# A change to a kernel

A Trainium2 kernel in raw Bass. Each change is traced through the code before it is run; then its result is given, and at the end why.

## The inputs

From the reference program:

~~~python
kernel_name = 'mk_gnn_preln_d1_gnn_r64_d209f4'
_drawn_inputs = setup_inputs
def setup_inputs(seed: int=0):
    np.random.seed(seed)
    _w = jnp.asarray
    def _rec_inputs():
        import jax
        import jax.numpy as jnp
        _gk = jax.random.key(seed)
        x = -0.0001126 + 1 * jax.random.normal(jax.random.fold_in(_gk, 1), (50000, 256), jnp.float32)
        src = jax.random.randint(jax.random.fold_in(_gk, 2), (12500,), 0, 50000, jnp.int32)
        dst = jax.random.randint(jax.random.fold_in(_gk, 3), (12500,), 0, 50000, jnp.int32)
        _o = jnp.argsort(dst, stable=True)
        src = src[_o]
        dst = dst[_o]
        edge_type_8 = jax.random.randint(jax.random.fold_in(_gk, 12), (12500,), 0, 8, jnp.int32)
        return (x, src, dst, edge_type_8)
    x, src, dst, edge_type_8 = _rec_inputs()
    def _L0_gnn_setup():
        import jax, jax.numpy as jnp
        import numpy as np
        N = 30000
        E = 9375
        FIN = 256
        FOUT = 256
        R = 8
        key = jax.random.key(seed)
        ks = jax.random.split(key, 6)
        x = jax.random.normal(ks[0], (N, FIN), dtype=jnp.float32)
        W = jax.random.normal(ks[1], (R, FIN, FOUT), dtype=jnp.float32) * (1.0 / np.sqrt(FIN))
        W_root = jax.random.normal(ks[2], (FIN, FOUT), dtype=jnp.float32) * (1.0 / np.sqrt(FIN))
        bias = jax.random.normal(ks[3], (FOUT,), dtype=jnp.float32) * 0.01
        edge_index = jax.random.randint(ks[4], (2, E), 0, N, dtype=jnp.int64)
        edge_type = jax.random.randint(ks[5], (E,), 0, R, dtype=jnp.int64)
        return {'x': x, 'W': W, 'W_root': W_root, 'bias': bias, 'edge_index': edge_index, 'edge_type': edge_type}
    _L0_gnn_all = _L0_gnn_setup()
    _L0_gnn_in = {k: v for k, v in _L0_gnn_all.items() if k in ('W', 'W_root', 'bias')}
    del _L0_gnn_all
    return {'x': x, 'src': src, 'dst': dst, 'edge_type_8': edge_type_8, 'L0_gnn_W': _L0_gnn_in['W'], 'L0_gnn_W_root': _L0_gnn_in['W_root'], 'L0_gnn_bias': _L0_gnn_in['bias']}
def setup_inputs(seed=0):
    import zlib
    import numpy as np
    out = dict(_drawn_inputs(seed))
    spreads = {}
    factors = {'L0_gnn_bias': 8.0}
    for name, (base, spread) in spreads.items():
        noise = np.random.default_rng([zlib.crc32(name.encode()), seed]).standard_normal(out[name].shape)
        drawn = base * np.exp(spread * noise) if base else spread * noise
        out[name] = jnp.asarray(drawn.astype(out[name].dtype))
    for name, factor in factors.items():
        out[name] = (out[name] * factor).astype(out[name].dtype)
    return out
~~~

## The kernel

This version passes the check below. Parts that the changes do not touch are left out, as marked.

~~~python
from contextlib import ExitStack
import concourse.bass as bass
from concourse import mybir
F32 = mybir.dt.float32
F32R = mybir.dt.float32r
BF16 = mybir.dt.bfloat16
I32 = mybir.dt.int32
ALU = mybir.AluOpType
ACT = mybir.ActivationFunctionType
AX_X = mybir.AxisListType.X
P = 128
UNROLL = 4
DENSE, PAIRS = 4, 2
SLOTS = 4
EDGE = 4
PACK = 2 * EDGE
TYPE_BITS = 3
BIG = 1 << 20
EPS = 1e-05
SORT_BLOCKS = 10
SORT, LINK, MSG, BRIDGE, AGG, ROOT = range(6)
EDGES = (MSG, AGG)
SPLIT = {MSG: (2, 5), BRIDGE: (0, 1), AGG: (0, 1, 2, 3, 4, 5), ROOT: (0, 1)}
ORDERS = {MSG: ((None, 0), (None, 1), (0, None), (None, 2), (None, 3), (1, None)),
          AGG: ((0, None), (None, 0), (None, 1), (1, None), (None, 2), (None, 3))}
ROWS_ONLY = ((0, None), (1, None))
def cdiv(a, b):
    return -(-a // b)
def wait(eng, sem, value):
    if not isinstance(value, int) or value > 0:
        eng.wait_ge(sem, value)
class Plan:
    def __init__(self, n, f, e, r):
        self.N, self.F, self.E, self.R = n, f, e, r
        self.GROUP = P * DENSE
        self.STEPS = cdiv(n, self.GROUP)
        self.BLOCK = P - 1
        self.FULL = cdiv(e, self.BLOCK)
        self.BLOCKS = cdiv(self.FULL, EDGE) * EDGE
        self.TILES = cdiv((e + r * (P - 1)) // P, EDGE) * EDGE
        assert self.BLOCKS % SORT_BLOCKS == 0
        lengths = [self.BLOCKS // SORT_BLOCKS, 4, self.TILES // EDGE, 3, self.BLOCKS // EDGE]
        lengths.append(self.STEPS - sum(lengths))
        assert min(lengths) > 0
        self.first = [sum(lengths[:k]) for k in range(len(lengths) + 1)]
        self.split0 = [sum(n * self.splits(k) for k, n in enumerate(lengths[:kind])) for kind in range(len(lengths))]
        self.job0 = [sum(n * self.jobs_in(k) for k, n in enumerate(lengths[:kind])) for kind in range(len(lengths))]
    def kind(self, s):
        return max(k for k in (SORT, LINK, MSG, BRIDGE, AGG, ROOT) if self.first[k] <= s)
    def jobs_in(self, kind):
        return EDGE + PAIRS if kind in EDGES else PAIRS
    def splits(self, kind, before=EDGE + PAIRS):
        return sum(pos < before for pos in SPLIT.get(kind, ()))
    def count(self, slot, kinds, before):
        return sum(1 for s in range(before) if s % UNROLL == slot and self.kind(s) in kinds)
class Step:
    def __init__(self, plan, base, turn=None):
        self.plan, self.base, self.turn = plan, base, turn
        self.slot = base % UNROLL
        self.kind = plan.kind(base)
        self.next_kind = plan.kind(base + 1)
    def lin(self, a, c):
        return a * self.base + c if self.turn is None else self.turn * (a * UNROLL) + (a * self.base + c)
    def nth(self, a=1, c=0):
        return self.lin(a, c - a * self.plan.first[self.kind])
    def use(self, scale, c, kinds=range(6)):
        n = self.plan.count(self.slot, kinds, self.base)
        return scale * n + c if self.turn is None else self.turn * scale + (scale * n + c)
    def jobs(self):
        order = ORDERS.get(self.kind, ROWS_ONLY)
        first = Step(self.plan, self.base)
        return [(pos, pair, edge, first.job(pos) % SLOTS) for pos, (pair, edge) in enumerate(order)]
    def job(self, pos, c=0):
        return self.nth(self.plan.jobs_in(self.kind), self.plan.job0[self.kind] + pos + c)
    def last_job(self, c=0):
        return self.job(self.plan.jobs_in(self.kind) - 1, c)
    def is_split(self, pos):
        return pos in SPLIT.get(self.kind, ())
    def nth_split(self, pos, c=0):
        return self.nth(self.plan.splits(self.kind), self.plan.split0[self.kind] + self.plan.splits(self.kind, pos) + c)
    def scaled_early(self):
        return self.base > 0 and self.plan.kind(self.base - 1) in EDGES
    def back(self, pos, k):
        st = self
        while pos < k:
            if st.turn is None and st.base == 0:
                return None
            st, pos = st.after(-1), pos + len(st.after(-1).jobs())
        return st, pos - k
    def tiles(self):
        return DENSE + EDGE if self.kind in EDGES else DENSE
    def pairs(self):
        return self.tiles() // 2
    def after(self, k):
        return Step(self.plan, self.base + k, self.turn)
def run_steps(eng, plan, body, ends=None):
    for a, b in zip(plan.first[:-1], plan.first[1:]):
        if b <= (ends or plan.STEPS):
            head = a + UNROLL
            turns = (min(b, plan.STEPS - 1) - UNROLL - head) // UNROLL
            if turns < 2:
                head, turns = b, 0
            for s in range(a, head):
                body(Step(plan, s))
            if turns:
                with eng.Fori(0, turns) as turn:
                    for c in range(UNROLL):
                        body(Step(plan, head + c, turn))
            for s in range(head + UNROLL * turns, b):
                body(Step(plan, s))
def build(nc, x, src, dst, etype, W, W_root, bias, out):
    N, F = x.shape
    R = W.shape[0]
    E = src.shape[0]
    KC = F // P
    pl = Plan(N, F, E, R)
    BLOCK, BLOCKS, TILES, STEPS = pl.BLOCK, pl.BLOCKS, pl.TILES, pl.STEPS
    MSG0, AGG0, ROOT0 = (pl.first[k] for k in (MSG, AGG, ROOT))
    SORT_RING = 2 * SORT_BLOCKS
    COLS = TILES + BLOCKS
    TEVEN = cdiv(TILES, PACK) * PACK
    LASTROW = N - pl.GROUP
    PAD = N + 10000
    assert F == 2 * P and PAD + 1 < (1 << 16) and TILES <= P and BLOCKS <= P
    ctx = ExitStack()
    with ctx:
        def sb(name, shape, dt=F32):
            return ctx.enter_context(nc.sbuf_tensor(name, shape, dt))
        early = ExitStack()
        def pre(name, shape, dt=F32):
            return early.enter_context(nc.sbuf_tensor(name, shape, dt))
        def ps(name, shape, dt=F32):
            return ctx.enter_context(nc.psum_tensor(name, shape, dt))
        def sem(name):
            return ctx.enter_context(nc.semaphore(name))
        msgs = nc.dram_tensor("msgs", [TILES * P, F], F32, kind="Internal").ap()
        dsts = nc.dram_tensor("dsts", [BLOCKS, P], F32, kind="Internal").ap()
# ... lines 138 to 164 left out
        hT = [whole.enter_context(nc.sbuf_tensor(f"hT{v}", [P, 2 * KC, P], F32)) for v in range(SLOTS)]
# ... lines 166 to 171 left out
        iota_f = pre("iota_f", [P, P])
# ... lines 173 to 196 left out
        rowpf = pre("rowpf", [BLOCKS, 2, P])
        cols_ = pre("cols_", [P, BLOCKS])
        colk = pre("colk", [P, BLOCKS])
        coll = pre("coll", [P, BLOCKS])
        colq = pre("colq", [P, BLOCKS])
        lanes = pre("lanes", [P, SORT_RING, P])
        tiles2 = pre("tiles2", [P, SORT_RING, 2, TEVEN])
        keyc = pre("keyc", [P, TILES])
        keyr = pre("keyr", [TILES, P])
# ... lines 206 to 211 left out
        carryc = pre("carryc", [TILES, 2])
        begun = pre("begun", [1, R - 1, TILES])
        tile_type = pre("tile_type", [1, TEVEN])
        packs = pre("packs", [1, 3, TEVEN // 2])
        need = pre("need", [1, 2, BLOCKS])
        early.close()
        orow = sb("orow", [P, pl.FULL, F])
        psT = [ps(f"psT{v}", [P, 2 * KC, P]) for v in range(2)]
        psO = [ps(f"psO{v}", [P, 2, F]) for v in range(SLOTS)]
        psR = ps("psR", [P, 512])
        psP = ps("psP", [P, 512])
        turned_rows = (psP, psR)
        s_wr = sem("s_wr")
        s_w = sem("s_w")
        s_brows = sem("s_brows")
        rows_made = sem("rows_made")
        s_bias = sem("s_bias")
        s_list = sem("s_list")
        s_fill = sem("s_fill")
        s_pool = sem("s_pool")
        s_c = sem("s_c")
        s_pp = sem("s_pp")
        s_pv = sem("s_pv")
        s_lane = sem("s_lane")
        s_tile = sem("s_tile")
        s_perm = sem("s_perm")
        s_gidx = sem("s_gidx")
        s_types = sem("s_types")
        s_need = sem("s_need")
        s_eps = sem("s_eps")
        x_in = [sem(f"x_in{u}") for u in range(UNROLL)]
        x_out = [sem(f"x_out{u}") for u in range(UNROLL)]
        g_in = [sem(f"g_in{u}") for u in range(UNROLL)]
        m_in = [sem(f"m_in{u}") for u in range(UNROLL)]
        m_out = [sem(f"m_out{u}") for u in range(UNROLL)]
        fetches = sem("fetches")
        stats = sem("stats")
        std_ready = sem("std_ready")
        inv_ready = sem("inv_ready")
        nm_ready = sem("nm_ready")
        ln_ready = sem("ln_ready")
        normed = sem("normed")
        turned = sem("turned")
        hT_ready = sem("hT_ready")
        hb_ready = sem("hb_ready")
        wa_ready = sem("wa_ready")
        wb_ready = sem("wb_ready")
        prods = sem("prods")
        fin = sem("fin")
# ... lines 261 to 268 left out
        def node_rows(t, st):
            if st.turn is None:
                r0 = min(st.base * pl.GROUP, LASTROW)
                v = t[r0:r0 + pl.GROUP, :]
            else:
                v = t[bass.ds(st.lin(pl.GROUP, 0), pl.GROUP), :]
            return v.rearrange("(p j) f -> p (j f)", p=P)
        def flat(t):
            return t[:, :, :].rearrange("p a b -> p (a b)")
        @block.sync
        def _(sp):
            LAST = pl.FULL - 1
            TAIL = E - (BLOCK * LAST - 1)
# ... lines 282 to 304 left out
            def spread_dst(st):
                block = dsts[bass.ds(st.nth(EDGE), EDGE), :].rearrange("k e -> (k e)").rearrange("(a c) -> a c", a=1)
                sp.dma_start(smat[st.slot % 2][:, :, :].rearrange("p k e -> p (k e)"),
                             block.broadcast_to([P, EDGE * P])).then_inc(d_in[st.slot], 16)
            def relay(st):
                sp.wait_ge(x_out[st.slot], st.use(16, 16))
                sp.sem_inc(rows_out, 1)
# ... lines 312 to 337 left out
        def _(pool):
# ... lines 339 to 354 left out
            chain = [0]
            def link(ins):
                chain[0] += 1
                ins.then_inc(s_brows, 1)
                pool.wait_ge(s_brows, chain[0])
            G = nc.gpsimd
# ... lines 361 to 378 left out
            for b in range(BLOCKS):
                wait(pool, s_perm, b - SORT_RING + 1)
                nc.gpsimd.tensor_scalar(lanes[:, b % SORT_RING, :], iota_f[:, :], coll[:, b:b + 1], None,
                                        ALU.is_equal).then_inc(s_lane, 1)
            def gather_x(st):
                for k in range(EDGE):
                    c = st.nth(EDGE, k if st.kind == MSG else TILES + k)
                    nc.gpsimd.indirect_dma_start(
                        out=xg[st.slot][:, k, :], out_offset=None, in_=x[:, :],
                        in_offset=bass.IndirectOffsetOnAxis(ap=gidx[:, c:c + 1], axis=0)).then_inc(g_in[st.slot], 16)
            def gather_m(st):
                for k in range(EDGE):
                    c = st.nth(EDGE, k)
                    nc.gpsimd.indirect_dma_start(
                        out=mbuf[st.slot][:, k, :], out_offset=None, in_=msgs[:, :],
                        in_offset=bass.IndirectOffsetOnAxis(ap=midx[:, c:c + 1], axis=0)).then_inc(m_in[st.slot], 16)
# ... lines 395 to 397 left out
            for s in range(MSG0, ROOT0):
# ... lines 399 to 403 left out
                if s + 1 == pl.first[BRIDGE]:
                    for u in range(UNROLL):
                        pool.wait_ge(m_out[u], 16 * pl.count(u, (MSG,), STEPS))
                    pool.sem_inc(fetches, 1)
                    for t in range(AGG0, AGG0 + UNROLL):
# ... lines 409 to 423 left out
        def _(act):
            act.wait_ge(s_eps, 1)
            def deviations(st):
                n = st.tiles()
                act.wait_ge(stats, st.lin(1, 1))
                nc.scalar.activation(std[st.slot % 2][:, 0:n], raw[st.slot % 2][:, 0:n, 2], ACT.Sqrt, scale=1.0 / F,
                                     bias=eps[:, 0:1]).then_inc(std_ready, 1)
            def norm(st, j):
                pos, pair, edge, v = j
                u = st.slot
                if pos == 0:
                    act.wait_ge(ln_ready, st.lin(1, 1))
                wait(act, turned, st.job(pos, 1 - SLOTS))
                if pair is None:
                    t = DENSE + edge
                    ins = nc.scalar.activation(h[v][:, 0, :], xg[u][:, edge, :], ACT.Relu,
                                               scale=rstd[u][:, t:t + 1], bias=nmean[u][:, t:t + 1])
                else:
                    for c in range(2):
                        t = 2 * pair + c
                        ins = nc.scalar.activation(h[v][:, c, :], xin[u][:, t, :], ACT.Relu,
                                                   scale=rstd[u][:, t:t + 1], bias=nmean[u][:, t:t + 1])
                ins.then_inc(normed, 1)
            def evacuate(st, j):
                pos, pair, edge, v = j
                act.wait_ge(turned, st.job(pos, 1))
                wait(act, prods, st.job(pos, 1 - SLOTS))
                n = KC if pair is None else 2 * KC
                into = hT_a if st.is_split(pos) else hT
                nc.scalar.activation(into[v][:, 0:n, :], psT[v % 2][:, 0:n, :], ACT.Copy).then_inc(hT_ready, 1)
            def carry_on(st, j):
                pos, pair, edge, v = j
                if st.kind != AGG or pair is not None or (st.turn is None and st.base == ROOT0 - 1 and edge == EDGE - 1):
                    return
                nxt = st if edge + 1 < EDGE else st.after(1)
                k = (edge + 1) % EDGE
                if k == 0:
                    act.wait_ge(m_in[nxt.slot], nxt.use(16 * EDGE, 16 * EDGE, (AGG,)))
                act.wait_ge(prods, st.job(pos, 1))
                nc.scalar.activation(mbuf[nxt.slot][0:1, k, :], psO[v][0:1, 0, :], ACT.Copy).then_inc(carry, 1)
# ... lines 464 to 490 left out
        def _(dve):
            chain = [0]
            def link(ins):
                chain[0] += 1
                ins.then_inc(s_c, 1)
                dve.wait_ge(s_c, chain[0])
            V = nc.vector
            pe_done = [0]
            def from_pe():
                pe_done[0] += 1
                dve.wait_ge(s_pp, pe_done[0])
            def to_pe(ins):
                ins.then_inc(s_pv, 1)
            def bn(st, pairs):
                u = st.slot
                for q in pairs:
                    if q == 0:
                        dve.wait_ge(x_in[u], st.use(16, 16))
                    if q == DENSE // 2:
                        dve.wait_ge(g_in[u], st.use(16 * EDGE, 16 * EDGE, EDGES))
                    rows2 = xin[u][:, 2 * q:2 * q + 2, :] if q < DENSE // 2 else xg[u][:, 2 * q - DENSE:2 * q - DENSE + 2, :]
                    ins = V.bn_stats(raw[st.slot % 2][:, 2 * q:2 * q + 2, :].rearrange("p t c -> p (t c)"),
                                     rows2.rearrange("p t f -> p f t"))
                if q == st.pairs() - 1:
                    ins.then_inc(stats, 1)
            def scales(st):
                u, n = st.slot, st.tiles()
                dve.wait_ge(std_ready, st.lin(1, 1))
                V.reciprocal(rstd[u][:, 0:n], std[u % 2][:, 0:n]).then_inc(inv_ready, 1)
                dve.wait_ge(inv_ready, st.lin(1, 1))
                ins = V.scalar_tensor_tensor(out=nmean[u][:, 0:n], in0=raw[u % 2][:, 0:n, 1], scalar=-1.0,
                                             in1=rstd[u][:, 0:n], op0=ALU.mult, op1=ALU.mult)
                if st.kind == AGG:
                    ins.then_inc(nm_ready, 1)
                    dve.wait_ge(nm_ready, st.nth(1, 1))
                    V.memset(rstd[u][0:1, DENSE:DENSE + EDGE], 0.0)
                    ins = V.memset(nmean[u][0:1, DENSE:DENSE + EDGE], 0.0)
                ins.then_inc(ln_ready, 1)
            def statistics(s):
                bn(Step(pl, s), range(DENSE // 2))
            dve.wait_ge(s_pool, 9)
            link(V.tensor_copy(iota_f[:, :], iota_i[:, :]))
            link(V.tensor_copy(types[:, :], types_i[:, :]))
            dve.wait_ge(s_list, 16 * 9)
            link(V.tensor_copy(rowd[:, :], rowd_i[:, :]))
            link(V.tensor_copy(rows[:, :], rows_i[:, :]))
            link(V.tensor_copy(rowt[:, :], rowt_i[:, :]))
            link(V.tensor_copy(rowe[:, :], rowd[:, 0:P]))
            link(V.tensor_copy(rowe[:, 0:1], rowd[:, P - 1:P]))
            dve.sem_inc(s_dst, 1)
            link(V.tensor_tensor(rowx[:, :], rowd[:, 0:P], rowd[:, 1:P + 1], ALU.is_equal))
            link(V.scalar_tensor_tensor(out=rowo[:, :], in0=rowx[:, :], scalar=float(BIG), in1=rowd[:, 0:P],
                                        op0=ALU.mult, op1=ALU.add))
            link(V.memset(rowo[:, 0:1], float(BIG)))
            link(V.tensor_scalar(rowg[:, :], rowd[:, 0:P], float(N - 1), None, ALU.min))
            link(V.scalar_tensor_tensor(out=rowk[:, :], in0=rowt[:, :], scalar=65536.0, in1=rowd[:, 0:P],
                                        op0=ALU.mult, op1=ALU.add))
            link(V.tensor_scalar(rowk[:, :], rowk[:, :], 1.0, None, ALU.add))
            tb = rowt[:, 1:P].rearrange("b (a j) -> b a j", a=1).broadcast_to([BLOCKS, R, BLOCK])
            yb = types[0:BLOCKS, :].rearrange("b (r a) -> b r a", a=1).broadcast_to([BLOCKS, R, BLOCK])
            link(V.tensor_tensor(onehot[:, :, :], tb, yb, ALU.is_equal))
            link(V.tensor_tensor_scan(flat(rank), flat(notfirst), flat(onehot), 0.0, ALU.mult, ALU.add))
            rowtot = total[0:BLOCKS, 0, :]
            to_pe(V.tensor_copy(rowtot, rank[:, :, BLOCK - 1]))
# ... lines 555 to 560 left out
            link(V.tensor_copy(total[:, 2, :], total_i[:, 1, :]))
            link(V.tensor_tensor_scan(total[:, 3, :], ones[:, 0:R], total[:, 2, :], 0.0, ALU.mult, ALU.add))
            link(V.tensor_tensor(total[:, 4, :], total[:, 3, :], total[:, 2, :], ALU.subtract))
            link(V.scalar_tensor_tensor(out=total[0:BLOCKS, 5, :], in0=total[0:BLOCKS, 4, :], scalar=float(P),
                                        in1=psP[0:BLOCKS, 0:R], op0=ALU.mult, op1=ALU.add))
            link(V.tensor_scalar(total[0:BLOCKS, 5, :], total[0:BLOCKS, 5, :], -1.0, None, ALU.add))
            ob = total[0:BLOCKS, 5, :].rearrange("b (r a) -> b r a", a=1).broadcast_to([BLOCKS, R, BLOCK])
            for s in range(2):
                scales(Step(pl, s))
            link(V.tensor_tensor(rank[:, :, :], rank[:, :, :], ob, ALU.add))
            link(V.tensor_tensor(rank[:, :, :], rank[:, :, :], onehot[:, :, :], ALU.mult))
            link(V.memset(rowp[:, 0:1], 0.0))
            link(V.tensor_reduce(rowp[:, 1:P], rank[:, :, :].rearrange("b r j -> b j r"), AX_X, ALU.add))
            link(V.tensor_copy(rowp_i[:, 0, :], rowp[:, :]))
            link(V.tensor_scalar(rowp_i[:, 1, :], rowp_i[:, 0, :], P - 1, None, ALU.bitwise_and))
            link(V.tensor_scalar(rowp_i[:, 2, :], rowp_i[:, 0, :], 7, None, ALU.arith_shift_right))
            link(V.tensor_copy(rowpf[:, 0, :], rowp_i[:, 1, :]))
            link(V.tensor_copy(rowpf[:, 1, :], rowp_i[:, 2, :]))
            link(V.tensor_scalar(rowx[:, :], rowt[:, :], float(R), float(BIG), ALU.is_ge, ALU.mult))
            link(V.tensor_tensor(rowpf[:, 1, :], rowpf[:, 1, :], rowx[:, :], ALU.add))
            link(V.memset(rowpf[:, 1, 0:1], float(BIG)))
            for i, (row, col) in enumerate(((rowd, cold), (rows, cols_), (rowk, colk),
                                            (rowpf[:, 0, :], coll), (rowpf[:, 1, :], colq),
                                            (rowg, gidx[:, TILES:COLS]), (rowp, midx), (rowo, oidx))):
                if i == 0:
                    to_pe(V.tensor_copy(rank[0:1, 0, 0:1], rowd[0:1, 0:1]))
                from_pe()
                V.tensor_copy(col if i == 5 else col[:, :], turned_rows[i % 2][:, 0:BLOCKS]).then_inc(s_pv, 1)
            def one_hot_tiles(b):
                wait(dve, s_perm, b - SORT_RING + 1)
                for c, val in enumerate((cols_, colk)):
                    ins = V.tensor_scalar(tiles2[:, b % SORT_RING, c, :], iota_f[:, 0:TEVEN], colq[:, b:b + 1],
                                          val[:, b:b + 1], ALU.is_equal, ALU.mult)
                ins.then_inc(s_tile, 1)
            def take_keys():
                dve.wait_ge(s_perm, BLOCKS)
                V.tensor_copy(gidx[:, 0:TILES], psR[:, 0:TILES]).then_inc(s_gidx, 1)
                to_pe(V.tensor_copy(keyc[:, :], psR[:, TEVEN:TEVEN + TILES]))
                qb = iota_f[0:1, 0:TILES].rearrange("a (r q) -> a r q", r=1).broadcast_to([1, R - 1, TILES])
                eb = total[0:1, 3, 0:R - 1].rearrange("a (r q) -> a r q", q=1).broadcast_to([1, R - 1, TILES])
                link(V.tensor_tensor(begun[:, :, :], qb, eb, ALU.is_ge))
                link(V.memset(tile_type[:, :], 0.0))
                link(V.tensor_reduce(tile_type[:, 0:TILES], begun[:, :, :].rearrange("a r q -> a q r"), AX_X, ALU.add))
                low, n, bits = tile_type, TEVEN, TYPE_BITS
                for i in range(3):
                    n, into = n // 2, packs[:, i, 0:n // 2]
                    two = low[:, 0:2 * n].rearrange("a (q t) -> a t q", t=2)
                    link(V.scalar_tensor_tensor(out=into, in0=two[:, 1, :], scalar=float(1 << bits), in1=two[:, 0, :],
                                                op0=ALU.mult, op1=ALU.add))
                    low, bits = into, 2 * bits
                V.tensor_copy(packs_i[:, :], low).then_inc(s_types, 1)
            def run_lengths():
                from_pe()
                link(V.tensor_copy(keyr[:, :], psP[0:TILES, 0:P]))
                link(V.memset(same[:, :], 0.0))
                link(V.tensor_tensor(same[:, 1:P], keyr[:, 1:P], keyr[:, 0:P - 1], ALU.is_equal))
                link(V.tensor_tensor_scan(runf[:, :], same[:, 0:P], ones[0:TILES, :], 0.0, ALU.mult, ALU.add))
                link(V.tensor_scalar(gate[:, :], same[:, 1:P + 1], -1.0, 1.0, ALU.mult, ALU.add))
                link(V.tensor_tensor(gate[:, :], gate[:, :], runf[:, :], ALU.mult))
                link(V.tensor_tensor_scan(runt[:, ::-1], same[:, P:0:-1], gate[:, ::-1], 0.0, ALU.mult, ALU.add))
                to_pe(V.tensor_copy(same[:, 0:1], same[:, 0:1]))
            def join_runs():
# ... lines 623 to 625 left out
                T = TILES
                lr = link_row
                link(V.memset(lr[:, :, :], 0.0))
                joined, whole, fa, fc, fwd, bwd = (lr[:, c, :] for c in range(6))
                link(V.tensor_tensor(joined[:, 1:T], hk[:, 1:T], tk[:, 0:T - 1], ALU.is_equal))
                link(V.tensor_tensor(whole[:, 0:T], hk, tk, ALU.is_equal))
                link(V.tensor_tensor(fa[:, 1:T], joined[:, 1:T], whole[:, 0:T - 1], ALU.mult))
                link(V.tensor_tensor(fc[:, 1:T], joined[:, 1:T], ft[:, 0:T - 1], ALU.mult))
                link(V.tensor_tensor_scan(fwd[:, 0:T], fa[:, 0:T], fc[:, 0:T], 0.0, ALU.mult, ALU.add))
                link(V.tensor_tensor(fa[:, 0:T - 1], joined[:, 1:T], whole[:, 1:T], ALU.mult))
                link(V.tensor_tensor(fc[:, 0:T - 1], joined[:, 1:T], th[:, 1:T], ALU.mult))
                link(V.memset(fa[:, T - 1:T], 0.0))
                link(V.memset(fc[:, T - 1:T], 0.0))
                link(V.tensor_tensor_scan(bwd[:, 0:T][:, ::-1], fa[:, 0:T][:, ::-1], fc[:, 0:T][:, ::-1], 0.0,
                                          ALU.mult, ALU.add))
                to_pe(V.tensor_copy(tile_type[:, :], tile_type[:, :]))
            def run_weights():
                from_pe()
                link(V.tensor_copy(carryc[:, :], psP[0:TILES, 0:2]))
                for key_col, c in ((0, 0), (P - 1, 1)):
                    link(V.tensor_scalar(gate[:, :], keyr[:, :], keyr[:, key_col:key_col + 1], carryc[:, c:c + 1],
                                         ALU.is_equal, ALU.mult))
                    link(V.tensor_tensor(runt[:, :], runt[:, :], gate[:, :], ALU.add))
                link(V.tensor_scalar(runt[:, :], runt[:, :], 1.0, None, ALU.max))
                to_pe(V.reciprocal(runf[:, :], runt[:, :]))
            def take_weights():
                from_pe()
                link(V.tensor_copy(wcol[:, :], psP[:, 0:TILES]))
            def steps_needed():
                from_pe()
                link(V.tensor_copy(need[:, 0, :], psP[0:1, 0:BLOCKS]))
                link(V.tensor_copy(need_i[:, 0, :], need[:, 0, :]))
                link(V.tensor_scalar(need_i[:, 1, :], need_i[:, 0, :], 9, None, ALU.arith_shift_right))
                link(V.tensor_scalar(need[:, 0, :], need[:, 0, :], float(LASTROW), None, ALU.is_ge))
                link(V.tensor_copy(need[:, 1, :], need_i[:, 1, :]))
                link(V.tensor_tensor(need[:, 1, :], need[:, 1, :], need[:, 0, :], ALU.add))
                link(V.tensor_scalar(need[:, 1, :], need[:, 1, :], 1.0, float(STEPS), ALU.add, ALU.min))
                V.tensor_copy(need_i[:, 1, :], need[:, 1, :]).then_inc(s_need, 1)
            links = (take_keys, run_lengths, join_runs, run_weights)
            def select(st):
                u = st.slot
                dve.wait_ge(d_in[u], st.use(16, 16, (AGG,)))
                d = cold[:, bass.ds(st.nth(EDGE), EDGE)].rearrange("p (k a) -> p k a", a=1).broadcast_to([P, EDGE, P])
                V.tensor_tensor(smat[u % 2][:, :, :], smat[u % 2][:, :, :], d,
                                ALU.is_equal).then_inc(s_ready, 1)
            def split(st, j):
                pos, pair, edge, v = j
                if st.is_split(pos):
                    n = KC if pair is None else 2 * KC
                    dve.wait_ge(hT_ready, st.job(pos, 1))
                    wait(dve, prods, st.job(pos, 1 - SLOTS))
                    V.tensor_tensor(hT_b[v % 2][:, 0:n, :], psT[v % 2][:, 0:n, :], hT_a[v][:, 0:n, :].bitcast(F32),
                                    ALU.subtract).then_inc(hb_ready, 1)
            def split_after(st, j):
                nxt, p = (st, j[0] + 1) if j[0] + 1 < len(st.jobs()) else (st.after(1), 0)
                if not (st.turn is None and st.base == STEPS - 1 and p == 0):
                    split(nxt, nxt.jobs()[p])
            def finish(st, j):
                pos, pair, edge, v = j
                u = st.slot
                dve.wait_ge(prods, st.job(pos, 1))
                if pair is not None:
                    if pair == 0:
                        if not (st.turn is None and st.base < 2):
                            old = st.after(-2)
                            dve.wait_ge(x_out[old.slot], old.use(16, 16))
                    V.scalar_tensor_tensor(out=xout[u % 2][:, 2 * pair:2 * pair + 2, :], in0=psO[v][:, :, :],
                                           scalar=0.0, in1=xin[u][:, 2 * pair:2 * pair + 2, :],
                                           op0=ALU.max, op1=ALU.add).then_inc(fin, 1)
                elif st.kind == MSG:
                    if edge == 0:
                        wait(dve, m_out[u], st.use(16, 0, (MSG,)))
                    V.tensor_scalar(mbuf[u][:, edge, :], psO[v][:, 0, :],
                                    wcol[:, bass.ds(st.nth(EDGE, edge), 1)], None, ALU.mult).then_inc(fin, 1)
                else:
                    if not (st.turn is None and st.base == ROOT0 - 1 and edge == EDGE - 1):
                        dve.wait_ge(carry, st.nth(EDGE, edge + 2))
                    pad = st.turn is None and st.nth(EDGE, edge) >= pl.FULL
                    into = mbuf[u][:, edge, :] if pad else (orow[:, bass.ds(st.nth(EDGE, edge), 1), :]
                                                            .rearrange("p a f -> p (a f)"))
                    V.scalar_tensor_tensor(out=into, in0=psO[v][:, 0, :],
                                           scalar=0.0, in1=xg[u][:, edge, :],
                                           op0=ALU.max, op1=ALU.add).then_inc(fin, 1)
            def body(st):
                jobs, left = st.jobs(), STEPS if st.turn is not None else STEPS - st.base
                nxt, far = st.after(1), st.after(2)
                if st.turn is None and st.base == AGG0:
                    dve.wait_ge(m_in[st.slot], 16 * EDGE)
                    V.memset(mbuf[st.slot][0:1, 0, :], 0.0).then_inc(carry, 1)
                if st.kind not in EDGES:
                    if st.scaled_early():
                        scales(nxt)
                    sort = (range((st.base + 1) * SORT_BLOCKS, min((st.base + 2) * SORT_BLOCKS, BLOCKS))
                            if st.kind == SORT else ())
                    for b in sort[:SORT_BLOCKS // 2]:
                        one_hot_tiles(b)
                    if left > 2:
                        bn(far, range(far.pairs()))
                    split_after(st, jobs[0])
                    finish(st, jobs[0])
                    if st.kind == LINK:
                        links[st.nth()]()
                    for b in sort[SORT_BLOCKS // 2:]:
                        one_hot_tiles(b)
                    if left > 2:
                        scales(far)
                    split_after(st, jobs[1])
                    finish(st, jobs[1])
                    if nxt.kind == AGG:
                        select(nxt)
                    return
                for i, j in enumerate(jobs):
                    split_after(st, j)
                    if i == 0 and st.turn is None and st.base == MSG0:
                        take_weights()
                    finish(st, j)
                    if i == 0:
                        bn(far, range(0, 1))
                    if i == 1:
                        if st.scaled_early():
                            scales(nxt)
                        bn(far, range(1, 2))
                    if i == 2 and nxt.kind == AGG:
                        select(nxt)
                    if i >= 3 and i - 1 < far.pairs():
                        bn(far, range(i - 1, i))
                if st.turn is None and st.base == MSG0 + 1:
                    steps_needed()
            for b in range(SORT_BLOCKS):
                one_hot_tiles(b)
            dve.wait_ge(wa_ready, 1)
            V.tensor_tensor(wr_b[:, :, :], wr_sb[:, :, :], wr_a[:, :, :].bitcast(F32), ALU.subtract).then_inc(wb_ready, 1)
            run_steps(dve, pl, body)
        @block.tensor
        def _(pe):
            MM = nc.tensor.matmul
            ready = [0]
            def from_dve():
                ready[0] += 1
                pe.wait_ge(s_pv, ready[0])
            pe.wait_ge(s_pool, 9)
            from_dve()
            rowtot = total[0:BLOCKS, 0, :]
            MM(psP[0:BLOCKS, 0:R], upper[0:BLOCKS, 0:BLOCKS], rowtot, start=True, stop=True)
            MM(psP[:, 16:16 + R], ones[0:BLOCKS, :], rowtot, start=True, stop=True).then_inc(s_pp, 1)
            from_dve()
            for i, row in enumerate((rowd, rows, rowk, rowpf[:, 0, :], rowpf[:, 1, :], rowg, rowp, rowo)):
                if i >= 2:
                    from_dve()
                nc.tensor.transpose(turned_rows[i % 2][:, 0:BLOCKS], row[:, 0:P], ident[0:BLOCKS, 0:BLOCKS]).then_inc(s_pp, 1)
            from_dve()
            from_dve()
            def permute(b):
                pe.wait_ge(s_lane, b + 1)
                pe.wait_ge(s_tile, b + 1)
                MM(psR[:, 0:2 * TEVEN], lanes[:, b % SORT_RING, :],
                   tiles2[:, b % SORT_RING, :, :].rearrange("p a q -> p (a q)"),
                   start=(b == 0), stop=(b == BLOCKS - 1)).then_inc(s_perm, 1)
            def turn_keys():
                from_dve()
                nc.tensor.transpose(psP[0:TILES, 0:P], keyc[:, :], ident[:, :]).then_inc(s_pp, 1)
            def turn_ends():
                from_dve()
                for c, col in enumerate((keyr[:, 0:1], keyr[:, P - 1:P], runf[:, P - 1:P], runt[:, 0:1])):
                    ins = nc.tensor.transpose(psR[0:1, c * TILES:(c + 1) * TILES], col, ident[0:TILES, 0:TILES])
                ins.then_inc(s_pp, 1)
            def turn_carries():
                from_dve()
                for c in range(2):
                    ins = MM(psP[0:TILES, c:c + 1], link_row[:, 4 + c, 0:TILES], ones[0:1, 0:1], start=True, stop=True)
                ins.then_inc(s_pp, 1)
            def turn_weights():
                from_dve()
                nc.tensor.transpose(psP[:, 0:TILES], runf[:, :], ident[0:TILES, 0:TILES]).then_inc(s_pp, 1)
            def turn_last_dst():
                nc.tensor.transpose(psP[0:1, 0:BLOCKS], rowd[:, P - 1:P],
                                    ident[0:BLOCKS, 0:BLOCKS]).then_inc(s_pp, 1)
            links = (turn_keys, turn_ends, turn_carries, turn_weights)
            pe.wait_ge(s_wr, 16 * KC)
            pe.wait_ge(rows_made, 1)
            def biased_in(st, j):
                return 2 if j[1] is not None else 1 if st.kind == AGG else 0
            def add_bias(st, j, t):
                pos, pair, edge, v = j
                if t == 0:
                    wait(pe, fin, st.job(pos, 1 - SLOTS))
                MM(psO[v][:, t, :], (ones3 if edge is None else ones3_agg)[:, :], bias_rows[:, :],
                   start=(t == 0), stop=False, skip_group_check=True)
            def turn(st, j, owner=None, due=None):
                pos, pair, edge, v = j
                parts = biased_in(owner, due) if due else 0
                pe.wait_ge(normed, st.job(pos, 1))
                wait(pe, hT_ready, st.job(pos, 1 - 2))
                before = st.back(pos, 2)
                if before:
                    step, p = before
                    if step.is_split(p):
                        pe.wait_ge(hb_ready, step.nth_split(p, 1))
                for t in range(1 if pair is None else 2):
                    for k in range(KC):
                        ins = nc.tensor.transpose(psT[v % 2][:, t * KC + k, :], h[v][:, t, k * P:(k + 1) * P], ident[:, :])
                        if t * KC + k == (KC if pair is None else 2 * KC) - 1:
                            ins.then_inc(turned, 1)
                        if t * KC + k < parts:
                            add_bias(owner, due, t * KC + k)
            pack = []
            def types_of(st):
                if st.turn is None and st.base == MSG0:
                    pe.wait_ge(s_types, 1)
                    pe.wait_ge(s_w, 16 * KC)
                n = st.base - MSG0
                if n % 2 == 0:
                    c = n // 2 if st.turn is None else st.turn * (UNROLL // 2) + n // 2
                    pack[:] = [nc.tensor.value_load(packs_i[0:1, bass.ds(c, 1)], min_val=0,
                                                    max_val=(1 << TYPE_BITS * PACK) - 1)]
                return {e: (pack[0] >> (TYPE_BITS * (n % 2 * EDGE + e))) & (R - 1) for e in range(EDGE)}
            def product(st, j, types):
                pos, pair, edge, v = j
                r = types.get(edge)
                pe.wait_ge(hT_ready, st.job(pos, 1))
                if st.kind == MSG and edge is not None:
                    wait(pe, fin, st.job(pos, 1 - SLOTS))
                if pair is not None:
                    if st.is_split(pos):
                        if st.turn is None and pos == 0 and st.base == pl.first[MSG]:
                            pe.wait_ge(wb_ready, 1)
                        terms = ((hT_a, wr_a), (hT_a, wr_b), (hT_b, wr_a))
                    else:
                        terms = ((hT, wr_sb),)
                    for i, (left, right) in enumerate(terms):
                        if i == 2:
                            pe.wait_ge(hb_ready, st.nth_split(pos, 1))
                        for t in range(2):
                            for k in range(KC):
                                ins = MM(psO[v][:, t, :], left[v % len(left)][:, t * KC + k, :], right[:, k, :], start=False,
                                         stop=(i == len(terms) - 1 and t == 1 and k == KC - 1), skip_group_check=True)
                elif st.kind == MSG:
                    for k in range(KC):
                        ins = MM(psO[v][:, 0, :], hT[v][:, k, :], w_sb[:, bass.ds(r * F + k * R * F, F)],
                                 start=(k == 0), stop=(k == KC - 1))
                else:
                    u = st.slot
                    terms = ((hT_a, wr_a), (hT_a, wr_b), (hT_b, wr_a)) if st.is_split(pos) else ((hT, wr_sb),)
                    for i, (left, right) in enumerate(terms):
                        if i == 2:
                            pe.wait_ge(hb_ready, st.nth_split(pos, 1))
                        for k in range(KC):
                            MM(psO[v][:, 0, :], left[v % len(left)][:, k, :], right[:, k, :], start=False, stop=False,
                               skip_group_check=True)
                    if edge == 0:
                        pe.wait_ge(s_ready, st.nth(1, 1))
                        pe.wait_ge(m_in[u], st.use(16 * EDGE, 16 * EDGE, (AGG,)))
                    pe.wait_ge(carry, st.nth(EDGE, edge + 1))
                    ins = MM(psO[v][:, 0, :], smat[u % 2][:, edge, :], mbuf[u][:, edge, :], start=False, stop=True,
                             skip_group_check=True)
                ins.then_inc(prods, 1)
            def body(st):
                jobs = st.jobs()
# ... lines 884 to 887 left out
                else:
                    turn(st, jobs[0])
                types = types_of(st) if st.kind == MSG else {}
                if st.kind == SORT:
                    sort = range(st.base * SORT_BLOCKS, (st.base + 1) * SORT_BLOCKS)
                    for b in sort[:SORT_BLOCKS // 2]:
                        permute(b)
                for a, b in zip(jobs[1:], jobs[:-1]):
                    turn(st, a, st, b)
                    product(st, b, types)
                    if st.turn is None and b[0] == 0 and pl.first[LINK] < st.base <= MSG0:
                        links[st.base - pl.first[LINK] - 1]()
                    if st.turn is None and b[0] == 0 and st.base == MSG0 + 1:
                        turn_last_dst()
                if st.kind == SORT:
                    for b in sort[SORT_BLOCKS // 2:]:
                        permute(b)
# ... lines 905 to 909 left out
_INS = ["x", "src", "dst", "edge_type_8", "L0_gnn_W", "L0_gnn_W_root", "L0_gnn_bias"]
def kernel(**inputs):
# ... lines 912 to 917 left out
    for name in _INS:
        a = _np.ascontiguousarray(inputs[name])
        arrays[f"in_{name}_dram"] = a
        args.append(nc.dram_tensor(f"in_{name}_dram", a.shape, _mybir.dt.from_np(a.dtype), kind="ExternalInput").ap())
    out = nc.dram_tensor("out_dram", inputs["x"].shape, _mybir.dt.float32, kind="ExternalOutput").ap()
# ... lines 923 to 926 left out
~~~

## The check

Each version is built for the chip and then run in the instruction-level simulator with its race detector on. The run must end, and the outputs must be finite and agree with the reference within bounds. A version can fail by a data race, a semaphore race, a deadlock, NaN or inf, wrong values, a read of memory that it has not written, or a refusal by the build. The simulator fills memory that was never written with NaN and refuses most reads of bytes that still belong to an earlier tile.

## Change 1, to the kernel above

~~~diff
--- before.py
+++ after.py
@@ -18,9 +18,10 @@
 BIG = 1 << 20
 EPS = 1e-05
 SORT_BLOCKS = 10
+BATCH = SORT_BLOCKS // 2
 SORT, LINK, MSG, BRIDGE, AGG, ROOT = range(6)
 EDGES = (MSG, AGG)
-SPLIT = {MSG: (2, 5), BRIDGE: (0, 1), AGG: (0, 1, 2, 3, 4, 5), ROOT: (0, 1)}
+SPLIT = {SORT: (1,), MSG: (2, 5), BRIDGE: (0, 1), AGG: (0, 1, 2, 3, 4, 5), ROOT: (0, 1)}
 ORDERS = {MSG: ((None, 0), (None, 1), (0, None), (None, 2), (None, 3), (1, None)),
           AGG: ((0, None), (None, 0), (None, 1), (1, None), (None, 2), (None, 3))}
 ROWS_ONLY = ((0, None), (1, None))
@@ -233,6 +234,7 @@
         s_pp = sem("s_pp")
         s_pv = sem("s_pv")
         s_lane = sem("s_lane")
+        s_hot = sem("s_hot")
         s_tile = sem("s_tile")
         s_perm = sem("s_perm")
         s_gidx = sem("s_gidx")
@@ -586,12 +588,20 @@
                     to_pe(V.tensor_copy(rank[0:1, 0, 0:1], rowd[0:1, 0:1]))
                 from_pe()
                 V.tensor_copy(col if i == 5 else col[:, :], turned_rows[i % 2][:, 0:BLOCKS]).then_inc(s_pv, 1)
-            def one_hot_tiles(b):
-                wait(dve, s_perm, b - SORT_RING + 1)
-                for c, val in enumerate((cols_, colk)):
-                    ins = V.tensor_scalar(tiles2[:, b % SORT_RING, c, :], iota_f[:, 0:TEVEN], colq[:, b:b + 1],
-                                          val[:, b:b + 1], ALU.is_equal, ALU.mult)
-                ins.then_inc(s_tile, 1)
+            def batch(c):
+                ring = c * BATCH % SORT_RING
+                return tiles2[:, ring:ring + BATCH, 0, :], tiles2[:, ring:ring + BATCH, 1, :]
+            def over_tiles(cols, c):
+                return cols[:, c * BATCH:(c + 1) * BATCH].rearrange("p (b a) -> p b a", a=1).broadcast_to([P, BATCH, TEVEN])
+            def one_hot_tiles(c):
+                wait(dve, s_perm, (c + 1) * BATCH - SORT_RING)
+                q = iota_f[:, 0:TEVEN].rearrange("p (b q) -> p b q", b=1).broadcast_to([P, BATCH, TEVEN])
+                V.tensor_tensor(batch(c)[1], q, over_tiles(colq, c), ALU.is_equal).then_inc(s_hot, 1)
+            def carry_values(c):
+                into_src, into_key = batch(c)
+                dve.wait_ge(s_hot, c + 1)
+                V.tensor_tensor(into_src, into_key, over_tiles(cols_, c), ALU.mult)
+                V.tensor_tensor(into_key, into_key, over_tiles(colk, c), ALU.mult).then_inc(s_tile, 1)
             def take_keys():
                 dve.wait_ge(s_perm, BLOCKS)
                 V.tensor_copy(gidx[:, 0:TILES], psR[:, 0:TILES]).then_inc(s_gidx, 1)
@@ -715,18 +725,19 @@
                 if st.kind not in EDGES:
                     if st.scaled_early():
                         scales(nxt)
-                    sort = (range((st.base + 1) * SORT_BLOCKS, min((st.base + 2) * SORT_BLOCKS, BLOCKS))
-                            if st.kind == SORT else ())
-                    for b in sort[:SORT_BLOCKS // 2]:
-                        one_hot_tiles(b)
+                    sort = range(2 * st.base + 2, 2 * st.base + 4) if st.next_kind == SORT else ()
+                    for c in sort:
+                        one_hot_tiles(c)
                     if left > 2:
                         bn(far, range(far.pairs()))
+                    for c in sort[:1]:
+                        carry_values(c)
                     split_after(st, jobs[0])
                     finish(st, jobs[0])
                     if st.kind == LINK:
                         links[st.nth()]()
-                    for b in sort[SORT_BLOCKS // 2:]:
-                        one_hot_tiles(b)
+                    for c in sort[1:]:
+                        carry_values(c)
                     if left > 2:
                         scales(far)
                     split_after(st, jobs[1])
@@ -751,8 +762,10 @@
                         bn(far, range(i - 1, i))
                 if st.turn is None and st.base == MSG0 + 1:
                     steps_needed()
-            for b in range(SORT_BLOCKS):
-                one_hot_tiles(b)
+            for c in range(2):
+                one_hot_tiles(c)
+            for c in range(2):
+                carry_values(c)
             dve.wait_ge(wa_ready, 1)
             V.tensor_tensor(wr_b[:, :, :], wr_sb[:, :, :], wr_a[:, :, :].bitcast(F32), ALU.subtract).then_inc(wb_ready, 1)
             run_steps(dve, pl, body)
@@ -777,7 +790,7 @@
             from_dve()
             def permute(b):
                 pe.wait_ge(s_lane, b + 1)
-                pe.wait_ge(s_tile, b + 1)
+                pe.wait_ge(s_tile, b // BATCH + 1)
                 MM(psR[:, 0:2 * TEVEN], lanes[:, b % SORT_RING, :],
                    tiles2[:, b % SORT_RING, :, :].rearrange("p a q -> p (a q)"),
                    start=(b == 0), stop=(b == BLOCKS - 1)).then_inc(s_perm, 1)
@@ -847,7 +860,7 @@
                     wait(pe, fin, st.job(pos, 1 - SLOTS))
                 if pair is not None:
                     if st.is_split(pos):
-                        if st.turn is None and pos == 0 and st.base == pl.first[MSG]:
+                        if st.turn is None and st.base == 0:
                             pe.wait_ge(wb_ready, 1)
                         terms = ((hT_a, wr_a), (hT_a, wr_b), (hT_b, wr_a))
                     else:
~~~

### Trace

1. The diff, in order.
 - Constants: `BATCH = 5`. `SPLIT` gains `SORT: (1,)`, so the second job of each SORT step uses `hT_a`, `hT_b`, `wr_a`, `wr_b` and `hb_ready`.
 - Semaphores: `s_hot` is added.
 - `one_hot_tiles(b)` becomes `one_hot_tiles(c)` plus `carry_values(c)`, over five ring slots of `tiles2`. `s_tile` now counts batches.
 - DVE `body`: a new `sort` range and new call places.
 - DVE prologue: batches 0 and 1.
 - PE `permute`: waits `s_tile >= b // BATCH + 1`.
 - PE `product`: the `wb_ready` wait moves to `st.base == 0`.

2. Sizes. N=50000 gives STEPS=98. FULL=99, BLOCKS=100, TILES=108, TEVEN=112, ring 20. Lengths are 10, 4, 27, 3, 25, 29, so SORT is steps 0..9 and `first` is [0,10,14,41,44,69,98]. For SORT, `turns = (10-4-4)//4 = 0`, so every SORT step is static, with integer batch numbers.

3. Coverage of batches. The prologue makes 0 and 1. Step s makes 2s+2 and 2s+3 while `next_kind == SORT`, which holds for s=0..8: step 0 makes 2,3; step 4 makes 10,11; step 8 makes 18,19. Step 9 makes none. That is 20 batches, or 100 blocks. Each step makes both one-hots and carries `sort[:1]`, then `sort[1:]`. None is missing or doubled.

4. Can a batch overwrite slots that PE still reads? Batch c covers slots 5c%20..+4, last used by blocks 5c-20..5c-16, so `s_perm >= 5c-15` is needed. The code waits for `(c + 1) * BATCH - SORT_RING` = 5c-15. For c=4 this is 5, and for c=19 it is 80. Exact. The slice never wraps, since 20 is a multiple of 5.

5. Does PE read too early? Block 0 needs `s_tile >= 1`, block 4 needs 1, block 5 needs 2, block 99 needs 20. The increment sits on the key multiply, the last of the batch's ops. The src multiply before it has no increment. VectorE is strict FIFO and its next op starts only when the pipe is empty, and the old loop likewise signalled only on its second write. The reader sees both halves.

6. Same-engine hazards. Both multiplies read the one-hot written by `one_hot_tiles`. The Trainium skill's VectorE page says the drain does not make such a read safe; `dve.wait_ge(s_hot, c + 1)` does. With batches 2s+2 and 2s+3 both issued, increments arrive in issue order from one engine, so value 2s+3 means batch 2s+2. Between the two multiplies, the second writes `into_key` which the first reads. That is a read followed by a write in a FIFO engine whose next op is held until the first has drained; the first has consumed its inputs. The in-place multiply uses one identical pattern, as `select` does with `smat`.

7. Values. Before: (q == colq) * val. Now hot in slot 1, src = hot*cols_, key = hot*colk, with hot overwritten last. Same numbers; pads with BIG give hot=0. All operands are F32 in SBUF from partition 0, shape [128,5,112]: `q` steps 0 over the batch, `cols` steps 0 over the tile, the same kind of broadcast as in `select`.

8. Are `cols_`, `colk`, `colq` complete when first read? They are copies i=1, 2 and 4. The transpose for i=6 follows a PE wait on five earlier copies, and DVE waits for that transpose before copy 6. Landed.

9. Can the earlier `s_perm` wait deadlock? At the start of step s, batch 2s+3 needs `s_perm >= 10s`, all permutes of PE steps up to s-1. Block 10s-1 needs `s_tile >= 2s`, and batch 2s-1 was carried in DVE step s-2. PE step s-1 otherwise waits for ACT's `normed` and `hT_ready`, for `fin` three jobs back and for `hb_ready` of splits in DVE steps up to s-1. The pool's lanes wait only on `s_perm`. No edge from PE step s-1 into DVE step s appears, so there is no cycle. PE lines around the last product are left out (body); no guess is made.

10. Split counters. `split0` for MSG becomes 10 from the table. SORT step s, pos 1: `nth_split(1, 1)` = s+1. DVE's `split_after(st, jobs[0])` issues exactly that split once a step. Step 0 pos 0 is not split, so no call misses it. LINK has none. From MSG on, waits and increments both shift by 10.

11. `hT_b` reuse. Job 2s+1 has v=1 or 3, so always `hT_b[1]`. The wait `prods >= 2s-2` does not cover the previous reader, job 2s-1. Is it raced? DVE has already run `finish` of job 2s-1 in step s-1, whose wait is `prods >= 2s`. For s=1: `finish` waited for 2, so job 1 is over. Covered.

12. `psT[1]` reuse. DVE reads it in `split` after `hT_ready >= 2s+2`. The PE turn of job 2s+3 calls `back(1, 2)`, landing on step s pos 1, which is split, and waits `hb_ready >= s+1`. Step 10 pos 1 reaches step 9 and waits for 10. No bank collision or overwrite. ACT's next write to `psT[1]` does not exist; it only reads it, after that next turn.

13. Does the split in step s wait on anything behind it? It needs the evacuation of job 2s+1, which needs PE's turn of it and `prods >= 2s-2`. The turn's bias for job 2s needs `fin` 2s-3. `bn(far)` is issued before the split, so ACT's `deviations(far)` is fed wherever it lies. `finish` of job 2s needs product 2s, issued without `hb_ready` of this step. No cycle.

14. `wr_a` and `wr_b`. The old wait asked for pos 0 of MSG, which is neither a pair nor split, so it never ran. Now step 0 pos 1 is the first split product and waits `wb_ready`, incremented after DVE waited `wa_ready`, so both tensors are ready. DVE reaches it in the prologue, with no wait on PE steps. `hT_a[v]` is indexed to 3 in AGG already, so v=1,3 is in range.

15. The allocations of `hT_a`, `hT_b` and `wr_b` are in left-out lines; any overlap with early buffers cannot be seen. One extra semaphore is below the 256 on the core, of which some are reserved.

16. No fault was found. The riskiest new access is the `hT_b[1]` rewrite each SORT step, closed by `dve.wait_ge(prods, st.job(pos, 1))` in the preceding `finish`; next is the unsignalled pair of multiplies, closed by VectorE's in-order draining. The forecast is a pass, with some doubt for the hidden allocations and ACT order.

Verdict before the run: it passes the check (chance of passing: 84 in 100).

### Result

The version passed the check. It also gave the right result on a Trainium2 chip.

## Why change 1 passed

A near version deadlocked:

~~~text
DeadlockException: Deadlock detected!
simulate(): machine quiescent with 38 timeline(s) still parked — deadlock:
  core 0 I-3390: parked on SemWait { wait: SyncWait { sync_type: semaphore, id: 146, ant_name: Some("turned"), wait_mode: sem_ge_imm, wait_value: Some(3), wait_reg: None }, receive_overhead_ns: 8 }
  core 0 I-5231: parked on SemWait { wait: SyncWait { sync_type: semaphore, id: 151, ant_name: Some("prods"), wait_mode: sem_ge_imm, wait_value: Some(1), wait_reg: None }, receive_overhead_ns: 7 }
[cut]
~~~

From that version to this one:

~~~diff
--- before.py
+++ after.py
@@ -22,5 +22,5 @@
 SORT, LINK, MSG, BRIDGE, AGG, ROOT = range(6)
 EDGES = (MSG, AGG)
-SPLIT = {SORT: (0,), MSG: (2, 5), BRIDGE: (0, 1), AGG: (0, 1, 2, 3, 4, 5), ROOT: (0, 1)}
+SPLIT = {SORT: (1,), MSG: (2, 5), BRIDGE: (0, 1), AGG: (0, 1, 2, 3, 4, 5), ROOT: (0, 1)}
 ORDERS = {MSG: ((None, 0), (None, 1), (0, None), (None, 2), (None, 3), (1, None)),
           AGG: ((0, None), (None, 0), (None, 1), (1, None), (None, 2), (None, 3))}
~~~

The easiest thing to break was the start of the split sequence. DVE makes `hT_b` only through `split_after(st, j)`, which splits the job after `j`. No printed call splits job 0 of step 0. With `SORT: (1,)`, the first split is job 1. It is issued by `split_after(st, jobs[0])` before `finish(st, jobs[0])`, and job 0 takes the unsplit `((hT, wr_sb),)` product.

The near version had `SORT: (0,)`. PE's product of job 0 then waits for `hb_ready` at least 1. The first increment would come from `split_after(st, jobs[1])`, for step 1's job 0. DVE reaches that only after `finish(st, jobs[0])`, which waits for `prods` 1, the product PE cannot complete.

The parked `prods` wait at 1 is likely that `finish`. The `turned` wait at 3 is likely ACT's `evacuate` of job 2, since PE had turned only jobs 0 and 1. The message names neither engine, and PE's own wait is not in the printed part. The rule comes from the code, with the message fitting it.

The moved `wb_ready` wait now runs: job 1 of step 0 is the first product to read `wr_b`, and `st.base == 0` covers it.

The trace in hindsight. The forecast was right. Step 10 decided it: "Step 0 pos 0 is not split, so no call misses it". Step 13 added that product 2s needs no `hb_ready` of its own step.

Step 5's "its next op starts only when the pipe is empty" and step 6's "whose next op is held until the first has drained" are false. The Trainium skill's VectorE page says an op that is not held starts earlier, and these operands appear to share start quadrants. Step 16's "closed by VectorE's in-order draining" repeats the same error. No wait or drain stands between the first multiply's reads and the second's in-place writes; the run reported no race for them.

Step 15 rested on left-out allocations, and step 9 set aside left-out PE lines; the simulator pass settles those doubts for the checker.

To carry over. When a look-ahead routine produces something for the next job only, check that the first job of the first step never consumes it unless a prologue call makes it, and that each job's producer is issued before the same engine waits for an earlier product that depends on it.
